# A change to a kernel

A Trainium2 kernel in raw Bass. Each change is traced through the code before it is run; then its result is given, and at the end why.

## The inputs

From the reference program:

~~~python
kernel_name = 'mk_gnn_preln_d1_gnn_r8_674e66'
~~~

The reference program's inputs, by name, type and shape:

~~~text
x: float32 [6250, 128]
src: int32 [200000]
dst: int32 [200000]
edge_attr_4: float32 [200000, 4]
L0_gnn_t_emb: float32 [512]
L0_gnn_c1_w1: float32 [260, 128]
L0_gnn_c1_b1: float32 [128]
L0_gnn_c1_g: float32 [128]
L0_gnn_c1_bt: float32 [128]
L0_gnn_c1_w2: float32 [128, 128]
L0_gnn_c1_b2: float32 [128]
L0_gnn_c2_w1: float32 [260, 128]
L0_gnn_c2_b1: float32 [128]
L0_gnn_c2_g: float32 [128]
L0_gnn_c2_bt: float32 [128]
L0_gnn_c2_w2: float32 [128, 128]
L0_gnn_c2_b2: float32 [128]
L0_gnn_tm_w: float32 [512, 128]
L0_gnn_tm_b: float32 [128]
L0_gnn_n1_g: float32 [128]
L0_gnn_n1_b: float32 [128]
L0_gnn_n2_g: float32 [128]
L0_gnn_n2_b: float32 [128]
L0_gnn_qw: float32 [128, 128]
L0_gnn_qb: float32 [128]
L0_gnn_kw: float32 [128, 128]
L0_gnn_kb: float32 [128]
L0_gnn_vw: float32 [128, 128]
L0_gnn_vb: float32 [128]
L0_gnn_ew: float32 [4, 8]
L0_gnn_eb: float32 [8]
L0_gnn_ow: float32 [128, 128]
L0_gnn_ob: float32 [128]
L0_gnn_an_g: float32 [128]
L0_gnn_an_b: float32 [128]
~~~

## The kernel

This version passes the check below. Parts that the changes do not touch are left out, as marked.

~~~python
from contextlib import ExitStack
import numpy as np
import concourse.bass as bass
from concourse import mybir
F32 = mybir.dt.float32
BF16 = mybir.dt.bfloat16
I32 = mybir.dt.int32
ALU = mybir.AluOpType
ACT = mybir.ActivationFunctionType
AX = mybir.AxisListType
P = 128
N_NODES, N_EDGES, D = 6250, 200000, 128
HEADS, GROUPS, ED, TD = 8, 8, 4, 512
HD = D // HEADS
GC = D // GROUPS
BLOCKS = -(-N_NODES // P)
NODES = BLOCKS * P
TILES = 4
SUPER = TILES * P
DEPTH = 4
ITERS = -(-N_EDGES // (DEPTH * SUPER))
SUPERS = DEPTH * ITERS
EDGES = SUPERS * SUPER
CHUNK = 7
CHUNKS = BLOCKS // CHUNK
WIN = P // HEADS
WINDOWS = NODES // WIN
# ... lines 28 to 32 left out
CC = CHUNK * D
NEG = -1e30
RANGE_AT = (0, 6, 12, 21)
RANGE_BITS = (6, 6, 9, 9)
# ... lines 37 to 39 left out
ROOT_STEPS = 8
PEN = 2.0 ** 50
assert CHUNKS * CHUNK == BLOCKS and TAB_P * 4 == SUPERS
def wait(eng, sem, value):
    if isinstance(value, int) and value <= 0:
        return
    eng.wait_ge(sem, value)
def hold(eng, sem, value, paced):
    if isinstance(value, int) and value <= 0:
        return
    eng.wait_ge(sem, value)
    eng.sem_inc(paced, 1)
def slots(eng, last_lag, body):
    def turn(i):
        for h in range(DEPTH):
            def stage(lag, h=h):
                back, r = divmod(h - lag, DEPTH)
                k = i + back
                if isinstance(k, int) and not 0 <= k < ITERS:
                    return None
                return DEPTH * k + r, r, k
            body(stage)
    tail = -(-last_lag // DEPTH)
    for i in range(tail + 1):
        turn(i)
    with eng.Fori(tail + 1, ITERS) as i:
        turn(i)
    for i in range(ITERS, ITERS + tail):
        turn(i)
def build(nc, io, out):
    ctx = ExitStack()
    with ctx:
        def sb(name, shape, dt=F32):
            return ctx.enter_context(nc.sbuf_tensor(name, shape, dt))
        live = []
        def sem(name):
            live.append(nc.alloc_semaphore(name))
            return live[-1]
# ... lines 78 to 81 left out
        def dram(name, shape, dt=F32):
            return nc.dram_tensor(name, shape, dt, kind="Internal").ap()
# ... lines 84 to 87 left out
        dst_digits = dram("dst_digits", [2, EDGES], BF16)
        ea_parts = dram("ea_parts", [9 * ED, EDGES], BF16)
# ... lines 90 to 93 left out
        ps = ctx.enter_context(nc.psum_tensor("ps", [P, 8, 512], F32))
        def bank(k):
            return ps[:, k, :]
        def banks(k, cols):
            return ps[:, k:k + 2, :].rearrange("p a b -> p (a b)")[:, 0:cols]
        ident, ident_b = sb("ident", [P, P]), sb("ident_b", [P, P], BF16)
        iota_row = sb("iota_row", [P, P])
        node_of = sb("node_of", [P, BLOCKS])
        win_node = sb("win_node", [P, WINDOWS + 1])
# ... lines 103 to 108 stand in the diff
        dst_parts = sb("dst_parts", [P, BLOCKS, 3, D], BF16)
        acc = sb("acc", [P, BLOCKS, ACC_W])
        hidden = sb("hidden", [P, BLOCKS, D])
        w_pair = [sb(f"w_pair{n}", [P, 2, D]) for n in range(2)]
        w_edge = [sb(f"w_edge{n}", [9 * ED, D], BF16) for n in range(2)]
        b1_row = [sb(f"b1_row{n}", [P, D]) for n in range(2)]
        w_qkv, b_qkv = sb("w_qkv", [P, 3, D]), [sb(f"b_qkv{r}", [P, D]) for r in range(3)]
# ... lines 116 to 122 left out
        def chain(eng, step, base):
            count = [0]
            def done(ins):
                count[0] += 1
                ins.then_inc(step, 1)
                eng.wait_ge(step, base + count[0])
            return done
        def split_parts(dve, done, rest, to):
            for part in range(3):
                done(dve.tensor_copy(to[part], rest))
                if part < 2:
                    done(dve.tensor_tensor(rest, rest, to[part], ALU.subtract))
        def root_steps(dve, v, y, t, p):
            a, b_, c, d = ROOT
            return (lambda: dve.tensor_scalar(v, v, EPS, None, ALU.add),
# ... lines 138 to 140 left out
                    lambda: dve.scalar_tensor_tensor(p, t, a, t, ALU.add, ALU.mult),
                    lambda: dve.scalar_tensor_tensor(p, p, b_, t, ALU.add, ALU.mult),
                    lambda: dve.scalar_tensor_tensor(p, p, c, t, ALU.add, ALU.mult),
                    lambda: dve.scalar_tensor_tensor(y, p, d, y, ALU.add, ALU.mult))
        st = ExitStack()
        pid_i = st.enter_context(nc.sbuf_tensor("pid_i", [P, 1], I32))
        pid_f = st.enter_context(nc.sbuf_tensor("pid_f", [P, 1], F32))
# ... lines 148 to 153 stand in the diff
        digit_i = st.enter_context(nc.sbuf_tensor("digit_i", [TAB_P, 2, 4 * SUPER], I32))
        digit_b = st.enter_context(nc.sbuf_tensor("digit_b", [TAB_P, 2, 4 * SUPER], BF16))
        rows_f = st.enter_context(nc.sbuf_tensor("rows_f", [TAB_P, 4, SUPER], F32))
        ends_f = st.enter_context(nc.sbuf_tensor("ends_f", [TAB_P, 4, 2], F32))
        ends_i = st.enter_context(nc.sbuf_tensor("ends_i", [TAB_P, 4, 2], I32))
        range_i = st.enter_context(nc.sbuf_tensor("range_i", [TAB_P, 4, 4], I32))
        range_f = st.enter_context(nc.sbuf_tensor("range_f", [TAB_P, 4, 4], F32))
        range_o = st.enter_context(nc.sbuf_tensor("range_o", [TAB_P, 4, 4], I32))
        word = st.enter_context(nc.sbuf_tensor("word", [TAB_P, 4], I32))
        cols_i = st.enter_context(nc.sbuf_tensor("cols_i", [P, SUPERS * TILES], I32))
        w_raw = st.enter_context(nc.sbuf_tensor("w_raw", [P, 8, D], F32))
        w_mean = st.enter_context(nc.sbuf_tensor("w_mean", [P, 8, GROUPS], F32))
        w_edge_f = st.enter_context(nc.sbuf_tensor("w_edge_f", [ED, 2, D], F32))
        w_edge_b = st.enter_context(nc.sbuf_tensor("w_edge_b", [ED, 2, 3, D], BF16))
        ea_f = acc[:, :, :].rearrange("p b c -> p (b c)")[:, 0:EA_COLS]
        ea_b = dst_parts[:, :, :, :].rearrange("p b k c -> p (b k c)").rearrange("p (a e) -> p a e", a=3)
        with st:
            iota_done, dst_in, weights_in, step = sem("iota_done"), sem("dst_in"), sem("weights_in"), sem("setup_step")
# ... lines 172 to 177 stand in the diff
                    pool.iota(pid_i[:, :], [[0, 1]], base=0, channel_multiplier=1).then_inc(iota_done, 1)
# ... lines 179 to 188 stand in the diff
                        w1 = io[f"L0_gnn_c{n + 1}_w1"]
                        for half in range(2):
                            sp.dma_start(w_raw[:, 4 * n + half, :], w1[half * D:(half + 1) * D, :]).then_inc(weights_in, 16)
                        sp.dma_start(w_raw[0:ED, 4 * n + 2, :], w1[2 * D:2 * D + ED, :]).then_inc(weights_in, 16)
                        sp.dma_start(w_raw[:, 4 * n + 3, :], row_vector(f"L0_gnn_c{n + 1}_b1")).then_inc(weights_in, 16)
                    for r, x in enumerate("qkv"):
                        sp.dma_start(w_qkv[:, r, :], io[f"L0_gnn_{x}w"]).then_inc(weights_in, 16)
# ... lines 196 to 199 left out
                    for d in range(2):
                        sp.dma_start(dst_digits[d, :].rearrange("(p e) -> p e", p=TAB_P), digit_b[:, d, :]).then_inc(digits_out, 16)
# ... lines 202 to 204 left out
                    sp.dma_start(ranges[:, :], ranges_d.rearrange("(a s) -> a s", a=1)).then_inc(ranges_in, 16)
                    sp.wait_ge(w_split, 10)
                    for n in range(2):
                        sp.dma_start(w_parts_d[n, :, :].rearrange("(p c) d -> c p d", c=ED), w_edge_b[:, n, :, :]).then_inc(w_out, 16)
                    sp.wait_ge(w_out, 32)
# ... lines 210 to 215 stand in the diff
                            row = ED * (3 * part + w_part)
# ... lines 217 to 222 stand in the diff
                def _(act):
                    act.wait_ge(ea_in, 16)
                    act.activation(ea_b[:, 0, :], ea_f, ACT.Copy).then_inc(ea_cut, 1)
                    for part in range(1, 3):
                        act.wait_ge(ea_left, part)
                        act.activation(ea_b[:, part, :], ea_f, ACT.Copy).then_inc(ea_cut, 1)
                @block.vector
                def _(dve):
                    count = [0]
                    def done(ins):
                        count[0] += 1
                        ins.then_inc(step, 1)
                        dve.wait_ge(step, count[0])
# ... lines 236 to 247 left out
                    ends = range_f[:, :, :].rearrange("p c (t e) -> p (c t) e", e=2)[:, :, 1]
                    done(dve.tensor_scalar(ends, ends, 1.0, None, ALU.add))
                    done(dve.tensor_copy(range_o[:, :, :], range_f[:, :, :]))
                    for n in range(1, 4):
                        done(dve.tensor_scalar(range_o[:, :, n], range_o[:, :, n], RANGE_AT[n], None, ALU.logical_shift_left))
# ... lines 253 to 259 stand in the diff
                    done(dve.tensor_copy(ident_b[:, :], ident[:, :]))
                    for part in range(1, 3):
                        dve.wait_ge(ea_cut, part)
                        dve.tensor_tensor(ea_f, ea_f, ea_b[:, part - 1, :], ALU.subtract).then_inc(ea_left, 1)
                    done(dve.tensor_copy(node_of[:, :], node_i[:, :]))
                    done(dve.tensor_copy(win_node[:, :], win_i[:, :]))
                    done(dve.tensor_scalar(lane_i[:, :], pid_i[:, :], WIN - 1, None, ALU.bitwise_and))
                    done(dve.tensor_copy(lane_f[:, :], lane_i[:, :]))
                    done(dve.tensor_scalar(win_node[:, :], win_node[:, :], lane_f[:, 0:1], None, ALU.add))
                    done(dve.tensor_scalar(digit_w[:, :], iota_row[0:2, :], 0.0, 1.0, ALU.mult, ALU.add))
                    done(dve.memset(digit_w[0:1, :], float(P)))
# ... lines 271 to 276 stand in the diff
                            w = w_raw[0:rows, 4 * n + r, :].rearrange("p (g c) -> p g c", c=GC)
                            mean = w_mean[0:rows, 4 * n + r, :]
                            to = (w_pair[n][:, 0, :], w_pair[n][:, 1, :], w_edge_f[:, n, :], b1_row[n][:, :])[r]
                            done(dve.tensor_reduce(mean, w, AX.X, ALU.add))
                            done(dve.tensor_scalar(mean, mean, -1.0 / GC, None, ALU.mult))
                            done(dve.tensor_tensor(to.rearrange("p (g c) -> p g c", c=GC), w,
                                                   mean.unsqueeze(2).to_broadcast([rows, GROUPS, GC]), ALU.add))
                    split = chain(dve, w_split, 0)
                    for n in range(2):
                        split_parts(dve, split, w_edge_f[:, n, :], [w_edge_b[:, n, part, :] for part in range(3)])
        with ExitStack() as st:
            def b(name, shape, dt=F32):
                return st.enter_context(nc.sbuf_tensor(f"ln_{name}", shape, dt))
            sq, mean = b("sq", [P, CHUNK, D]), b("mean", [P, CHUNK])
            var, rstd, root_t, root_p = (b(x, [P, BLOCKS]) for x in ("var", "rstd", "root_t", "root_p"))
            step, centred, squared, ready, kept, paced = (sem(f"ln_{n}") for n in ("step", "centred", "squared", "ready", "kept", "paced"))
            STEPS = 4
            with nc.Block() as block:
                @block.vector
                def _(dve):
                    dve.wait_ge(x_in, 16)
                    wide = lambda v: v.unsqueeze(2).to_broadcast([P, CHUNK, D])
# ... lines 299 to 312 left out
                    with dve.Fori(0, CHUNKS) as i:
                        blocks = bass.ds(CHUNK * i, CHUNK)
                        dve.scalar_tensor_tensor(hidden[:, blocks, :], hidden[:, blocks, :], 0.0, wide(rstd[:, blocks]),
                                                 ALU.max, ALU.mult).then_inc(ready, 1)
                @block.scalar
                def _(act):
                    with act.Fori(0, CHUNKS) as i:
                        hold(act, centred, i + 1, paced)
                        act.activation(sq[:, :, :], hidden[:, bass.ds(CHUNK * i, CHUNK), :], ACT.Square, scale=D ** -0.5).then_inc(squared, 1)
                @block.sync
                def _(sp):
                    sp.wait_ge(ready, CHUNKS)
                    sp.dma_start(resid.rearrange("(b p) c -> p b c", p=P), hidden[:, :, :]).then_inc(kept, 16)
                    sp.wait_ge(ea_out, 144)
        def project(tag, weights, biases, table, stores=()):
            n = len(weights)
            in_parts = n == 2
            with ExitStack() as st:
                def b(name, shape, dt=F32):
                    return st.enter_context(nc.sbuf_tensor(f"{tag}_{name}", shape, dt))
                stage, hT = b("stage", [P, CHUNK, D]), b("hT", [P, CC])
                rest = [b(f"rest{r}", [P, CHUNK, D]) for r in range(2 if in_parts else 1)]
# ... lines 335 to 340 left out
                parts = [banks(2 + 2 * r, CC).rearrange("p (k c) -> p k c", c=D) for r in range(n)]
# ... lines 342 to 346 left out
                with nc.Block() as block:
# ... lines 348 to 373 left out
                    def _(pe):
                        with pe.Fori(0, CHUNKS) as i:
                            pe.wait_ge(staged, i + 1)
                            for k in range(CHUNK):
                                last = pe.transpose(trans[:, k * D:(k + 1) * D], stage[:, k, :], ident[:, :])
                            last.then_inc(hT_ps, 1)
                            pe.wait_ge(hT_done, i + 1)
                            for r in range(n):
                                pe.wait_ge(part_free[r], i + 1)
                                for k in range(CHUNK):
                                    last = pe.matmul(parts[r][:, k, :], hT[:, k * D:(k + 1) * D], weights[r],
# ... lines 385 to 423 left out
        def span(eng, s):
            word = nc.values_load(ranges[0:1, bass.ds(s, 1)], engines=(ENGINES[eng],), min_val=0, max_val=2 ** 30 - 1,
                                  skip_runtime_bounds_check_because="made on the chip of dst, which lies in the nodes")
            part = lambda n, low, high: ((word >> RANGE_AT[n]) & (2 ** RANGE_BITS[n] - 1)).with_bounds(min_val=low, max_val=high)
# ... lines 428 to 436 left out
        def pairs(eng, ends, body, step=1):
# ... lines 438 to 445 left out
        def edge_sems(tag, names, loads):
            t = {x: sem(f"{tag}_{x}") for x in names}
            t.update({x: [sem(f"{tag}_{x}{r}") for r in range(DEPTH)] for x in loads})
            return t
# ... lines 450 to 460 left out
        def pick_act(act, S, picks, counters, ends, dst, apart, ready):
            reg, turn = counters
            def body(blk):
# ... lines 464 to 472 left out
        def pick_pe(pe, picks, counters, ends, to, rows):
            reg, turn = counters
            def body(blk):
# ... lines 476 to 478 left out
                for j in range(TILES):
                    for part in table:
                        names = picks.buffers[:, half, j * P:(j + 1) * P].rearrange("p a e -> p (a e)")
                        last = pe.matmul(to[:, j, :], names, part, start=False, stop=False, skip_group_check=True)
                last.then_inc(picks.used, 1)
# ... lines 484 to 487 left out
        class Scatter:
# ... lines 489 to 502 left out
            def names(self, dve, counters, before, ends, s, r, node_row):
                S, hot = self.S, self.hot[r % len(self.hot)]
                self.enter(dve, counters)
                def body(blk):
                    q = value(dve, counters[0], 1)
                    dve.wait_ge(S["sums"], value(dve, counters[1], 1) if len(counters) > 1 else q)
                    dve.tensor_tensor(hot[:, :, :], node_row[:, bass.ds(blk, 1), :].to_broadcast([P, TILES, P]),
                                      dst_cols[:, bass.ds(TILES * s, TILES)].unsqueeze(2).to_broadcast([P, TILES, P]),
                                      ALU.is_equal).then_inc(S["hot"], 1)
# ... lines 512 to 517 left out
            def add(self, dve, q, before):
# ... lines 519 to 526 left out
                dve.tensor_tensor(to, sums, to, ALU.add).then_inc(S["sums_free"], 1)
            def products(self, pe, counters, ends, r, vals, ready):
                S, g = self.S, r % len(self.hot)
                self.enter(pe, counters)
                def body(blk):
                    q = value(pe, counters[0], 1)
                    pe.wait_ge(*ready)
                    pe.wait_ge(S["hot"], q)
                    pe.wait_ge(S["sums_free"], (value(pe, counters[1], 1) if len(counters) > 1 else q) + 1)
                    for j in range(TILES):
                        last = pe.matmul(bank(SUMS[g])[:, 0:self.width], self.hot[g][:, j, :], vals[:, j, 0:self.width],
                                         start=(j == 0), stop=(j == TILES - 1))
# ... lines 539 to 545 stand in the diff
                pool.iota(node_row[:, :, :].bitcast(I32), [[P, BLOCKS], [1, P]], base=0, channel_multiplier=0).then_inc(made, 1)
            if dve:
                dve.wait_ge(made, 1)
                dve.tensor_copy(node_row[:, :, :], node_row[:, :, :].bitcast(I32)).then_inc(made, 1)
                dve.wait_ge(made, 2)
        def conv(tag, layer):
            with ExitStack() as st:
                def b(name, shape, dt=F32):
                    return st.enter_context(nc.sbuf_tensor(f"{tag}_{name}", shape, dt))
                def b2(name, shape, dt=F32):
                    return [b(f"{name}{g}", shape, dt) for g in range(2)]
                def deep(name, shape, dt=F32):
                    return [b(f"{name}{r}", shape, dt) for r in range(DEPTH)]
                idx, dst, ea = deep("idx", [P, TILES], I32), deep("dst", [P, SUPER]), deep("ea", [9 * ED, SUPER], BF16)
# ... lines 560 to 568 left out
                S = edge_sems(tag, ("affine_in", "nodes", "hot", "sums", "sums_free", "ones",
# ... lines 570 to 573 left out
                MSG, SHIFT = (0, 1, 2, 3), (4, 5)
                MESSAGE, SQUARE, VARIANCE, SCALE, ADD_BETA, SILU, SCATTER = 1, 2, 2, 4, 4, 5, 5
                grouped = [TILES * GROUPS, GC]
                BETA_STEPS = 9
                with nc.Block() as block:
                    @block.sync
                    def _(sp):
                        sp.dma_start(gamma[:, :], row_vector(f"L0_gnn_c{layer + 1}_g")).then_inc(S["affine_in"], 16)
                        sp.dma_start(beta[:, :], row_vector(f"L0_gnn_c{layer + 1}_bt")).then_inc(S["affine_in"], 16)
                        def body(stage):
                            s, r, k = stage(0)
                            hold(sp, S["rows_in"][r], 16 * TILES * k, S["sp_paced"])
                            sp.dma_start(idx[r][:, :], io["src_idx"][bass.ds(s, 1), :, :].rearrange("a p j -> (a p) j")).then_inc(S["idx_in"][r], 16)
                            hold(sp, S["picked"], s - (DEPTH - 1), S["sp_paced"])
                            sp.dma_start(dst[r][:, :], dst_rows[bass.ds(s, 1), :].to_broadcast([P, SUPER])).then_inc(S["dst_in"][r], 16)
                            hold(sp, S["message"], s - (DEPTH - 1), S["sp_paced"])
                            sp.dma_start(ea[r][:, :], ea_parts[:, bass.ds(s * SUPER, SUPER)]).then_inc(S["ea_in"][r], 16)
                        slots(sp, 0, body)
                    @block.gpsimd
                    def _(pool):
                        number_nodes(pool, None, node_row, S["nodes"])
                        def body(stage):
# ... lines 596 to 598 left out
                            for j in range(TILES):
                                pool.indirect_dma_start(
                                    rows[r][:, j, :], None, src_table,
                                    bass.IndirectOffsetOnAxis(idx[r][:, j:j + 1], 0)).then_inc(S["rows_in"][r], 16)
                        slots(pool, 0, body)
                    @block.tensor
                    def _(pe):
                        picked, scattered = picks.counters(pe), scatter.counters(pe)
                        kept = span_registers(pe, tag)
# ... lines 608 to 610 left out
                        def body(stage):
                            far = stage(SCATTER) and kept_span(pe, kept[stage(SCATTER)[1]])
                            near = stage(MESSAGE) and keep_span(pe, kept[stage(MESSAGE)[1]], span("pe", stage(MESSAGE)[0])[0])
                            if stage(MESSAGE):
# ... lines 615 to 617 left out
                                for p in range(3):
                                    last = pe.matmul(bank(MSG[r]).rearrange("p (j c) -> p j c", c=D), ident_b[:, :], rows[r][:, :, p * D:(p + 1) * D],
# ... lines 620 to 642 left out
                    def _(act):
                        picked = picks.counters(act)
                        act.sem_inc(picks.made, 1)
                        def body(stage):
# ... lines 647 to 725 left out
        def time_vector(tvec):
            with ExitStack() as st:
                def b(name, shape, dt=F32):
                    return st.enter_context(nc.sbuf_tensor(f"tv_{name}", shape, dt))
# ... lines 730 to 756 left out
        def node_update(tag, weight, bias, gain, shift, then):
# ... lines 758 to 760 left out
            with ExitStack() as st:
                def b(name, shape, dt=F32):
                    return st.enter_context(nc.sbuf_tensor(f"{tag}_{name}", shape, dt))
# ... lines 764 to 776 left out
                with nc.Block() as block:
# ... lines 778 to 869 left out
                    def _(pool):
                        if not attention:
                            pool.wait_ge(ready, 7)
                            with pool.Fori(0, CHUNKS) as i:
                                pool.wait_ge(held_done, i + 1)
                                pool.wait_ge(centred, i + 1)
                                pool.tensor_tensor(biased[:, :, :], row_of(bias_row), held[:, :, :].to_broadcast([P, CHUNK, D]), ALU.mult).then_inc(bias_done, 1)
                    @block.tensor
                    def _(pe):
                        pe.wait_ge(ready, 7)
                        with pe.Fori(0, CHUNKS) as i:
                            pe.wait_ge(staged, i + 1)
                            for k in range(CHUNK):
                                last = pe.transpose(trans[:, k * D:(k + 1) * D], stage[:, k, :], ident[:, :])
                            last.then_inc(flipped, 1)
                            pe.wait_ge(hT_done, i + 1)
                            for k in range(CHUNK):
                                last = pe.matmul(prod[:, k, :], hT[:, k, :], w[:, :], start=True, stop=True)
                            last.then_inc(product, 1)
                    @block.scalar
                    def _(act):
                        with act.Fori(0, CHUNKS) as i:
                            act.wait_ge(flipped, i + 1)
                            act.activation(flat(hT), trans, ACT.Copy).then_inc(hT_done, 1)
# ... lines 894 to 898 left out
        def logits_pass():
            with ExitStack() as st:
                def b(name, shape, dt=F32):
                    return st.enter_context(nc.sbuf_tensor(f"lg_{name}", shape, dt))
                def b2(name, shape, dt=F32):
# ... lines 904 to 929 stand in the diff
                                s, r, k = stage(0)
                                hold(sp, S["rows_in"][r], 16 * TILES * k, S["sp_paced"])
# ... lines 932 to 946 stand in the diff
                    def _(pool):
                        def body(stage):
                            s, r, k = stage(0)
                            hold(pool, S["idx_in"][r], 16 * (k + 1), S["pool_paced"])
                            hold(pool, S["prod"], s - (DEPTH - 1), S["pool_paced"])
                            hold(pool, S["v_out"][r], 16 * k, S["pool_paced"])
                            for j in range(TILES):
                                pool.indirect_dma_start(
                                    rows[r][:, j, :], None, kv_table,
                                    bass.IndirectOffsetOnAxis(idx[r][:, j:j + 1], 0)).then_inc(S["rows_in"][r], 16)
                        slots(pool, 0, body)
# ... lines 958 to 964 stand in the diff
                            if stage(PROJECT):
                                s, r, k = stage(PROJECT)
                                wait(pe, S["logits"], s - 1)
# ... lines 968 to 988 stand in the diff
                        seen, picked = counter(act, "lg_seen", 1), picks.counters(act)
                        act.sem_inc(picks.made, 1)
                        def body(stage):
                            win_ends = stage(TOP) and span("act", stage(TOP)[0])[1]
                            if stage(TOP):
                                s, r, k = stage(TOP)
                                def couple(w):
                                    q = value(act, seen, 1, WINDOWS * SUPERS)
                                    act.wait_ge(S["dst_again"], s + 1)
                                    for h in range(2):
                                        hold(act, S["top"], 2 * q - 1 + h, S["act_paced"])
# ... lines 1000 to 1011 stand in the diff
                            if stage(TOP):
                                act.wait_ge(S["far"], 2 * value(act, seen, 1, WINDOWS * SUPERS) - 2)
                                act.sem_inc(S["windows"], 1)
                        slots(act, TOP, body)
                    @block.vector
                    def _(dve):
                        seen, before = counter(dve, "lg_seen", 1), counter(dve, "lg_before", 0)
                        dve.sem_inc(picks.used, 2)
                        dve.sem_inc(S["top"], 2)
                        dve.sem_inc(S["top_kept"], 1)
# ... lines 1022 to 1025 left out
                        dve.memset(tops[:, :], NEG).then_inc(S["set"], 1)
                        dve.wait_ge(S["set"], 1)
                        def keep_top(q):
                            dve.wait_ge(S["top"], 2 * q)
                            to = tops[:, bass.ds(value(dve, before, 0, WINDOWS - 1), 2)]
                            dve.tensor_tensor(to, to, top[:, :], ALU.max).then_inc(S["top_kept"], 1)
                        def body(stage):
                            if stage(LOGIT):
                                s, r, k = stage(LOGIT)
                                dve.wait_ge(S["query"], s + 1)
                                dve.wait_ge(S["rows_in"][r], 16 * TILES * (k + 1))
                                dve.tensor_tensor(prod[:, :, :], bank(QUERY[r % 2]).rearrange("p (j c) -> p j c", c=D),
                                                  rows[r][:, :, 0:D], ALU.mult).then_inc(S["prod"], 1)
                            if stage(TOP + 1):
                                dve.wait_ge(S["top"], 2 * value(dve, seen, 1, WINDOWS * SUPERS))
                                dve.sem_inc(S["topped"], 1)
                            win_ends = stage(TOP) and span("dve", stage(TOP)[0])[1]
                            if stage(LOGIT):
# ... lines 1044 to 1054 stand in the diff
                                    q = value(dve, seen, 1, WINDOWS * SUPERS)
                                    keep_top(q)
                                    dve.wait_ge(S["spread"], s + 1)
# ... lines 1058 to 1072 stand in the diff
            with ExitStack() as st:
                quarter = WINDOWS // 4
                by_window = st.enter_context(nc.sbuf_tensor("by_window", [quarter, 4, WIN, HEADS], F32))
                by_block_max = st.enter_context(nc.sbuf_tensor("max_by_block", [P, BLOCKS, HEADS], F32))
                flipped, moved, written, loaded, step = (sem(f"max_{x}") for x in ("flipped", "moved", "written", "loaded", "step"))
                with nc.Block() as block:
                    @block.tensor
                    def _(pe):
                        for a in range(4):
                            last = pe.transpose(bank(0)[0:quarter, a * P:(a + 1) * P], tops[:, a * quarter:(a + 1) * quarter], ident[:, :])
                        last.then_inc(flipped, 1)
# ... lines 1084 to 1091 left out
                    def _(dve):
                        dve.wait_ge(flipped, 1)
                        for a in range(4):
                            last = dve.tensor_copy(by_window[:, a, :, :], bank(0)[0:quarter, a * P:(a + 1) * P].rearrange("w (h n) -> w n h", n=WIN))
                        last.then_inc(moved, 1)
# ... lines 1097 to 1102 left out
        def softmax_pass():
            with ExitStack() as st:
                def b(name, shape, dt=F32):
                    return st.enter_context(nc.sbuf_tensor(f"sm_{name}", shape, dt))
                def b2(name, shape, dt=F32):
                    return [b(f"{name}{g}", shape, dt) for g in range(2)]
                def deep(name, shape, dt=F32):
                    return [b(f"{name}{r}", shape, dt) for r in range(DEPTH)]
# ... lines 1111 to 1116 left out
                S = edge_sems("sm", ("set", "nodes", "picked", "hot", "sums", "sums_free", "sp_paced",
# ... lines 1118 to 1120 left out
                MAXIMUM, BELOW, LOAD_V, EXPONENT, WEIGHT, SCATTER = 1, 2, 2, 3, 4, 5
                with nc.Block() as block:
                    @block.sync
                    def _(sp):
                        def body(stage):
                            if stage(0):
                                s, r, k = stage(0)
                                hold(sp, S["picked"], s - (DEPTH - 1), S["sp_paced"])
                                sp.dma_start(dst[r][:, :], dst_rows[bass.ds(s, 1), :].to_broadcast([P, SUPER])).then_inc(S["dst_in"][r], 16)
# ... lines 1130 to 1138 left out
                    def _(pe):
                        picked, scattered = picks.counters(pe), scatter.counters(pe)
                        kept = span_registers(pe, "sm")
                        pe.wait_ge(S["set"], 1)
                        pe.matmul(bank(SUMS[0])[:, 0:ACC_W], hot[0][:, 0, :], vals[0][:, 0, :], start=True, stop=True).then_inc(S["sums"], 1)
                        def body(stage):
                            far = stage(SCATTER) and kept_span(pe, kept[stage(SCATTER)[1]])
# ... lines 1146 to 1149 left out
                            if stage(MAXIMUM):
# ... lines 1151 to 1156 left out
                                pe.matmul(maxima, digit_w[:, :], zeros[:, :], start=False, stop=True,
                                          skip_group_check=True).then_inc(S["maxima"], 1)
                        slots(pe, SCATTER, body)
                    @block.scalar
                    def _(act):
                        picked = picks.counters(act)
                        act.sem_inc(picks.made, 1)
                        def body(stage):
# ... lines 1165 to 1177 left out
                    def _(dve):
# ... lines 1179 to 1186 left out
                        def body(stage):
# ... lines 1188 to 1228 left out
        with nc.sbuf_tensor("logits", [P, SUPERS, TILES * HEADS], F32) as logits, \
                nc.sbuf_tensor("max_parts", [P, BLOCKS, 3, HEADS], BF16) as max_parts:
            with nc.sbuf_tensor("tops", [P, WINDOWS + 1], F32) as tops:
# ... lines 1232 to 1250 left out
    ea = np.zeros((EDGES, ED), a["edge_attr_4"].dtype)
# ... lines 1252 to 1259 left out
    io = {k[3:]: nc.dram_tensor(k, v.shape, mybir.dt.from_np(v.dtype), kind="ExternalInput").ap() for k, v in arrays.items()}
# ... lines 1261 to 1264 left out
~~~

## The check

Each version is built for the chip and then run in the instruction-level simulator with its race detector on. The run must end, and the outputs must be finite and agree with the reference within bounds. A version can fail by a data race, a semaphore race, a deadlock, NaN or inf, wrong values, a read of memory that it has not written, or a refusal by the build. The simulator fills memory that was never written with NaN and refuses most reads of bytes that still belong to an earlier tile.

## Change 1, to the kernel above

~~~diff
--- before.py
+++ after.py
@@ -103,6 +103,8 @@
         ranges = sb("ranges", [1, SUPERS], I32)
         dst_cols = sb("dst_cols", [P, SUPERS * TILES])
         digit_w = sb("digit_w", [2, P], BF16)
+        head_of = sb("head_of", [3 * HEADS, P], BF16)
+        w_bias = sb("w_bias", [9 * ED + 3, HEADS], BF16)
         neg_node = sb("neg_node", [P, BLOCKS])
         neg_win = sb("neg_win", [P, WINDOWS + 1])
         one_col = sb("one_col", [P, 1])
@@ -148,6 +150,13 @@
         iota_i = st.enter_context(nc.sbuf_tensor("iota_i", [P, P], I32))
         node_i = st.enter_context(nc.sbuf_tensor("node_i", [P, BLOCKS], I32))
         win_i = st.enter_context(nc.sbuf_tensor("win_i", [P, WINDOWS + 1], I32))
+        head_i = st.enter_context(nc.sbuf_tensor("head_i", [3 * HEADS, P], I32))
+        head_f = st.enter_context(nc.sbuf_tensor("head_f", [3 * HEADS, P], F32))
+        row_head = st.enter_context(nc.sbuf_tensor("row_head", [P, 1], F32))
+        bias_f = st.enter_context(nc.sbuf_tensor("bias_f", [ED, HEADS], F32))
+        bias_b = st.enter_context(nc.sbuf_tensor("bias_b", [ED, 3, HEADS], BF16))
+        const_f = st.enter_context(nc.sbuf_tensor("const_f", [1, HEADS], F32))
+        const_b = st.enter_context(nc.sbuf_tensor("const_b", [1, 3, HEADS], BF16))
         lane_i = st.enter_context(nc.sbuf_tensor("lane_i", [P, 1], I32))
         lane_f = st.enter_context(nc.sbuf_tensor("lane_f", [P, 1], F32))
         rows_i = st.enter_context(nc.sbuf_tensor("rows_i", [TAB_P, 4 * SUPER], I32))
@@ -172,6 +181,7 @@
             digits_out, ranges_out, ranges_in = sem("digits_out"), sem("ranges_out"), sem("ranges_in")
             rows_out, ea_in, ea_cut, ea_left, ea_out = (sem(x) for x in ("rows_out", "ea_in", "ea_cut", "ea_left", "ea_out"))
             w_split, w_out, w_edge_in, x_in = (sem(x) for x in ("w_split", "w_out", "w_edge_in", "x_in"))
+            bias_in, bias_split, bias_out = (sem(x) for x in ("bias_in", "bias_split", "bias_out"))
             with nc.Block() as block:
                 @block.gpsimd
                 def _(pool):
@@ -179,10 +189,13 @@
                     pool.iota(iota_i[:, :], [[1, P]], base=0, channel_multiplier=0).then_inc(iota_done, 1)
                     pool.iota(node_i[:, :], [[P, BLOCKS]], base=0, channel_multiplier=1).then_inc(iota_done, 1)
                     pool.iota(win_i[:, :], [[WIN, WINDOWS + 1]], base=0, channel_multiplier=0).then_inc(iota_done, 1)
+                    pool.iota(head_i[:, :], [[1, HEADS], [0, WIN]], base=0, channel_multiplier=0).then_inc(iota_done, 1)
                 @block.sync
                 def _(sp):
                     sp.dma_start(rows_i[:, :], io["dst_rows"].rearrange("(p c) e -> p (c e)", c=4)).then_inc(dst_in, 16)
                     sp.dma_start(cols_i[:, :], io["dst_cols"]).then_inc(dst_in, 16)
+                    sp.dma_start(bias_f[:, :], io["L0_gnn_ew"]).then_inc(bias_in, 16)
+                    sp.dma_start(const_f[:, :], io["L0_gnn_eb"].rearrange("(a n) -> a n", a=1)).then_inc(bias_in, 16)
                     sp.dma_start(hidden[:, :, :], io["x_rows"].rearrange("(b p) c -> p b c", p=P)).then_inc(x_in, 16)
                     sp.dma_start(ea_f, io["ea_rows"].rearrange("c (q e) -> (c q) e", q=EA_SPLIT)).then_inc(ea_in, 16)
                     for n in range(2):
@@ -210,6 +223,12 @@
                     for n in range(2):
                         for part in range(3):
                             sp.dma_start(w_edge[n][3 * ED * part:3 * ED * (part + 1), :], w_parts_d[n, :, :]).then_inc(w_edge_in, 16)
+                    sp.wait_ge(bias_split, 10)
+                    for part in range(3):
+                        for w_part in range(3):
+                            row = ED * (3 * part + w_part)
+                            sp.dma_start(w_bias[row:row + ED, :], bias_b[:, w_part, :]).then_inc(bias_out, 16)
+                        sp.dma_start(w_bias[9 * ED + part:9 * ED + part + 1, :], const_b[:, part, :]).then_inc(bias_out, 16)
                     sp.wait_ge(ea_cut, 3)
                     for part in range(3):
                         for w_part in range(3):
@@ -217,6 +236,7 @@
                             sp.dma_start(ea_parts[row:row + ED, :].rearrange("c (q e) -> (c q) e", q=EA_SPLIT), ea_b[:, part, :]).then_inc(ea_out, 16)
                     sp.wait_ge(rows_out, 16)
                     sp.wait_ge(digits_out, 32)
+                    sp.wait_ge(bias_out, 16 * 12)
                     sp.wait_ge(ranges_in, 16)
                     sp.wait_ge(w_edge_in, 96)
                 @block.scalar
@@ -253,7 +273,7 @@
                         done(dve.tensor_tensor(range_o[:, :, 0], range_o[:, :, 0], range_o[:, :, n], ALU.bitwise_or))
                     done(dve.tensor_copy(word[:, :], range_o[:, :, 0]))
                     done(dve.tensor_copy(dst_cols[:, :], cols_i[:, :]))
-                    dve.wait_ge(iota_done, 4)
+                    dve.wait_ge(iota_done, 5)
                     done(dve.tensor_copy(pid_f[:, :], pid_i[:, :]))
                     done(dve.tensor_copy(iota_row[:, :], iota_i[:, :]))
                     done(dve.tensor_scalar(ident[:, :], iota_row[:, :], pid_f[:, 0:1], None, ALU.is_equal))
@@ -271,6 +291,14 @@
                     done(dve.tensor_scalar(neg_node[:, :], node_of[:, :], -1.0, None, ALU.mult))
                     done(dve.tensor_scalar(neg_win[:, :], win_node[:, :], -PEN, None, ALU.mult))
                     done(dve.memset(one_col[:, :], 1.0))
+                    done(dve.tensor_scalar(lane_i[:, :], pid_i[:, :], HEADS - 1, None, ALU.bitwise_and))
+                    done(dve.tensor_copy(row_head[:, :], lane_i[:, :]))
+                    done(dve.tensor_copy(head_f[:, :], head_i[:, :]))
+                    done(dve.tensor_scalar(head_of[:, :], head_f[:, :], row_head[0:3 * HEADS, 0:1], None, ALU.is_equal))
+                    dve.wait_ge(bias_in, 32)
+                    split = chain(dve, bias_split, 0)
+                    split_parts(dve, split, bias_f[:, :], [bias_b[:, part, :] for part in range(3)])
+                    split_parts(dve, split, const_f[:, :], [const_b[:, part, :] for part in range(3)])
                     dve.wait_ge(weights_in, 224)
                     for n in range(2):
                         for r, rows in ((0, P), (1, P), (2, ED), (3, P)):
@@ -539,7 +567,7 @@
                     last.then_inc(S["sums"], 1)
                     self.step(pe, counters)
                 pairs(pe, ends, body)
-                pe.matmul(bank(self.spare)[:, 0:1], ident[:, :], ident[:, 0:1], start=True, stop=True).then_inc(S["vals_free"], 1)
+                pe.matmul(bank(self.spare)[:, 0:1], ident_b[:, :], ident_b[:, 0:1], start=True, stop=True).then_inc(S["vals_free"], 1)
         SUMS = (6, 7)
         def number_nodes(pool, dve, node_row, made):
             if pool:
@@ -904,26 +932,27 @@
                     return [b(f"{name}{g}", shape, dt) for g in range(2)]
                 def deep(name, shape, dt=F32):
                     return [b(f"{name}{r}", shape, dt) for r in range(DEPTH)]
-                idx, ea, digits = deep("idx", [P, TILES], I32), deep("ea", [ED + 1, SUPER]), deep("digits", [2, SUPER], BF16)
+                idx, ea, digits = deep("idx", [P, TILES], I32), deep("ea", [9 * ED + 3, SUPER], BF16), deep("digits", [2, SUPER], BF16)
                 rows = deep("rows", [P, TILES, 2 * D])
                 zeros = b("zeros", [2, SUPER], BF16)
                 picks = Picks("lg", b("pick", [P, 2, SUPER], BF16))
                 prod, dots = b("prod", [P, TILES, D]), b("dots", [P, TILES * HEADS])
-                lg, lg_wide = b2("lg", [P, TILES * HEADS]), b2("lg_wide", [P, TILES, P])
-                top, w_ea = b("top", [P, 2]), b("w_ea", [ED + 1, HEADS])
+                parts, rest = deep("parts", [P, TILES, 3, HEADS], BF16), b2("rest", [P, TILES, HEADS])
+                by_head = b2("by_head", [3 * HEADS, SUPER], BF16)
+                top = b("top", [P, 2])
                 spare = [acc[:, :, :].rearrange("p b c -> p (b c)")[:, n * SUPER:(n + 1) * SUPER] for n in range(DEPTH + 5)]
                 dst, masked, far, apart = spare[:DEPTH], spare[DEPTH:DEPTH + 2], spare[DEPTH + 2:DEPTH + 4], spare[DEPTH + 4]
-                S = edge_sems("lg", ("set", "weights", "sp_paced", "pool_paced", "act_paced",
-                                     "dve_paced", "dst_again", "query", "prod", "dots", "logits", "wide", "kept", "spread",
-                                     "far", "top", "top_kept", "windows", "topped"),
+                S = edge_sems("lg", ("set", "sp_paced", "pool_paced", "act_paced",
+                                     "dve_paced", "dst_again", "query", "prod", "dots", "logits", "first_part", "rest", "second_part", "parts",
+                                     "turned", "by_head", "spread", "far", "top", "top_kept", "windows", "topped"),
                               ("idx_in", "dst_in", "digits_in", "ea_in", "rows_in", "v_out"))
-                QUERY, EDGE, AGAIN, WIDE = (0, 1), (2, 3), (4, 5), (6, 7)
-                PROJECT, LOGIT, WIDEN, SPREAD, TOP = 1, 2, 3, 4, 5
+                QUERY, EDGE, TURNED, AGAIN, SPREAD_TO = (0, 1), 2, 3, (4, 5), (6, 7)
+                PROJECT, LOGIT, STORE_V, REST, PARTS, LOAD_DIGITS, TURN, SPREAD, TOP = 1, 2, 2, 3, 4, 4, 5, 6, 7
+                edge_bias = bank(EDGE)[:, 0:TILES * HEADS]
+                logits_of = lambda s: logits[:, bass.ds(s, 1), :].rearrange("p a (j h) -> p (a j) h", h=HEADS)
                 with nc.Block() as block:
                     @block.sync
                     def _(sp):
-                        sp.dma_start(w_ea[0:ED, :], io["L0_gnn_ew"]).then_inc(S["weights"], 16)
-                        sp.dma_start(w_ea[ED:ED + 1, :], io["L0_gnn_eb"].rearrange("(a n) -> a n", a=1)).then_inc(S["weights"], 16)
                         sp.wait_ge(S["set"], 1)
                         def body(stage):
                             if stage(0):
@@ -932,15 +961,17 @@
                                 sp.dma_start(idx[r][:, :], io["src_idx"][bass.ds(s, 1), :, :].rearrange("a p j -> (a p) j")).then_inc(S["idx_in"][r], 16)
                                 hold(sp, S["query"], s - (DEPTH - 1), S["sp_paced"])
                                 sp.dma_start(dst[r], dst_rows[bass.ds(s, 1), :].to_broadcast([P, SUPER])).then_inc(S["dst_in"][r], 16)
-                                sp.dma_start(ea[r][0:ED, :], io["ea_rows"][:, bass.ds(s * SUPER, SUPER)]).then_inc(S["ea_in"][r], 16)
-                            if stage(2):
-                                s, r, k = stage(2)
-                                hold(sp, S["dst_again"], s - (DEPTH - 1), S["sp_paced"])
-                                sp.dma_start(digits[r][:, :], dst_digits[:, bass.ds(s * SUPER, SUPER)]).then_inc(S["digits_in"][r], 16)
+                                sp.dma_start(ea[r][0:9 * ED, :], ea_parts[:, bass.ds(s * SUPER, SUPER)]).then_inc(S["ea_in"][r], 16)
+                            if stage(STORE_V):
+                                s, r, k = stage(STORE_V)
                                 hold(sp, S["rows_in"][r], 16 * TILES * (k + 1), S["sp_paced"])
                                 sp.dma_start(v_edges[bass.ds(s, 1), :, :].rearrange("a p (j c) -> (a p) j c", c=D),
                                              rows[r][:, :, D:2 * D]).then_inc(S["v_out"][r], 16)
-                        slots(sp, 2, body)
+                            if stage(LOAD_DIGITS):
+                                s, r, k = stage(LOAD_DIGITS)
+                                hold(sp, S["dst_again"], s - (DEPTH - 1), S["sp_paced"])
+                                sp.dma_start(digits[r][:, :], dst_digits[:, bass.ds(s * SUPER, SUPER)]).then_inc(S["digits_in"][r], 16)
+                        slots(sp, LOAD_DIGITS, body)
                         for r in range(DEPTH):
                             sp.wait_ge(S["v_out"][r], 16 * ITERS)
                     @block.gpsimd
@@ -958,7 +989,6 @@
                     @block.tensor
                     def _(pe):
                         picked = picks.counters(pe)
-                        pe.wait_ge(S["weights"], 32)
                         pe.wait_ge(S["set"], 1)
                         def body(stage):
                             near = stage(PROJECT) and span("pe", stage(PROJECT)[0])[0]
@@ -968,21 +998,27 @@
                                 pe.matmul(bank(QUERY[r % 2]), digit_w[:, :], zeros[:, :], start=True, stop=False, skip_group_check=True)
                                 pick_pe(pe, picks, picked, near, bank(QUERY[r % 2]).rearrange("p (j c) -> p j c", c=D), parts_of_dst)
                                 pe.wait_ge(S["ea_in"][r], 16 * (k + 1))
+                                wait(pe, S["logits"], s)
                                 for j in range(TILES):
-                                    last = pe.matmul(bank(EDGE[r % 2])[:, j * HEADS:(j + 1) * HEADS], ea[r][:, j * P:(j + 1) * P], w_ea[:, :],
-                                                     start=(j == 0), stop=(j == TILES - 1), skip_group_check=True)
+                                    last = pe.matmul(edge_bias[:, j * HEADS:(j + 1) * HEADS], ea[r][:, j * P:(j + 1) * P], w_bias[:, :],
+                                                     start=True, stop=True)
                                 last.then_inc(S["query"], 1)
+                            if stage(TURN):
+                                s, r, k = stage(TURN)
+                                pe.wait_ge(S["parts"], s + 1)
+                                wait(pe, S["by_head"], s)
+                                for j in range(TILES):
+                                    last = pe.matmul(bank(TURNED)[0:3 * HEADS, j * P:(j + 1) * P], parts[r][:, j, :, :].rearrange("p k h -> p (k h)"),
+                                                     ident_b[:, :], start=True, stop=True)
+                                last.then_inc(S["turned"], 1)
                             if stage(SPREAD):
                                 s, r, k = stage(SPREAD)
                                 wait(pe, S["windows"], s - 1)
                                 pe.wait_ge(S["digits_in"][r], 16 * (k + 1))
                                 pe.matmul(bank(AGAIN[r % 2]), digit_w[:, :], digits[r][:, :], start=True, stop=True).then_inc(S["dst_again"], 1)
-                                pe.wait_ge(S["wide"], s + 1)
+                                pe.wait_ge(S["by_head"], s + 1)
                                 wait(pe, S["topped"], s - 1)
-                                for j in range(TILES):
-                                    last = pe.matmul(bank(WIDE[r % 2])[:, j * P:(j + 1) * P], lg_wide[r % 2][:, j, :], ident[:, :],
-                                                     start=(j == 0), stop=(j == TILES - 1), skip_group_check=True)
-                                last.then_inc(S["spread"], 1)
+                                pe.matmul(bank(SPREAD_TO[r % 2]), head_of[:, :], by_head[r % 2][:, :], start=True, stop=True).then_inc(S["spread"], 1)
                         slots(pe, SPREAD, body)
                     @block.scalar
                     def _(act):
@@ -1000,12 +1036,20 @@
                                         act.activation(far[h], bank(AGAIN[r % 2]), ACT.Square, bias=neg_win[:, bass.ds(w + h, 1)], scale=PEN).then_inc(S["far"], 1)
                                     act.reg_add(seen, seen, 1)
                                 pairs(act, win_ends, couple, 2)
-                            if stage(WIDEN):
-                                s, r, k = stage(WIDEN)
-                                act.wait_ge(S["logits"], s + 1)
+                            if stage(REST):
+                                s, r, k = stage(REST)
+                                act.wait_ge(S["rest"], s + 1)
+                                act.activation(parts[r][:, :, 1, :], rest[r % 2][:, :, :], ACT.Copy).then_inc(S["second_part"], 1)
+                            if stage(LOGIT):
+                                s, r, k = stage(LOGIT)
+                                wait(act, S["turned"], s - (DEPTH - 1))
+                                hold(act, S["logits"], s + 1, S["act_paced"])
+                                act.activation(parts[r][:, :, 0, :], logits_of(s), ACT.Copy).then_inc(S["first_part"], 1)
+                            if stage(TURN):
+                                s, r, k = stage(TURN)
+                                act.wait_ge(S["turned"], s + 1)
                                 wait(act, S["spread"], s - 1)
-                                act.activation(lg_wide[r % 2][:, :, :].rearrange("p j (h n) -> p (j h) n", n=WIN),
-                                               lg[r % 2][:, :].unsqueeze(2).to_broadcast([P, TILES * HEADS, WIN]), ACT.Copy).then_inc(S["wide"], 1)
+                                act.activation(by_head[r % 2][:, :], bank(TURNED)[0:3 * HEADS, :], ACT.Copy).then_inc(S["by_head"], 1)
                             if stage(0):
                                 s, r, k = stage(0)
                                 pick_act(act, S, picks, picked, span("act", s)[0], dst[r], apart, (S["dst_in"][r], 16 * (k + 1)))
@@ -1044,11 +1088,19 @@
                                 s, r, k = stage(LOGIT)
                                 dve.wait_ge(S["prod"], s + 1)
                                 dve.tensor_reduce(dots[:, :], prod[:, :, :].rearrange("p j (h c) -> p (j h) c", c=HD), AX.X, ALU.add).then_inc(S["dots"], 1)
+                            if stage(REST):
+                                s3, r3, k3 = stage(REST)
+                                dve.wait_ge(S["first_part"], s3 + 1)
+                                wait(dve, S["second_part"], s3 - 1)
+                                dve.tensor_tensor(rest[r3 % 2][:, :, :], logits_of(s3), parts[r3][:, :, 0, :], ALU.subtract).then_inc(S["rest"], 1)
+                            if stage(LOGIT):
                                 dve.wait_ge(S["dots"], s + 1)
-                                wait(dve, S["kept"], s - 1)
-                                wait(dve, S["wide"], s - 1)
-                                dve.scalar_tensor_tensor(lg[r % 2][:, :], dots[:, :], HD ** -0.5, bank(EDGE[r % 2])[:, 0:TILES * HEADS],
-                                                         ALU.mult, ALU.add).then_inc(S["logits"], 1)
+                                dve.scalar_tensor_tensor(logits[:, bass.ds(s, 1), :].rearrange("p a c -> p (a c)"), dots[:, :], HD ** -0.5,
+                                                         edge_bias, ALU.mult, ALU.add).then_inc(S["logits"], 1)
+                            if stage(PARTS):
+                                s4, r4, k4 = stage(PARTS)
+                                dve.wait_ge(S["second_part"], s4 + 1)
+                                dve.tensor_tensor(parts[r4][:, :, 2, :], rest[r4 % 2][:, :, :], parts[r4][:, :, 1, :], ALU.subtract).then_inc(S["parts"], 1)
                             if stage(TOP):
                                 s, r, k = stage(TOP)
                                 def couple(w):
@@ -1058,15 +1110,11 @@
                                     dve.wait_ge(S["top_kept"], q + 1)
                                     for h in range(2):
                                         hold(dve, S["far"], 2 * q - 1 + h, S["dve_paced"])
-                                        dve.tensor_tensor_reduce(masked[h], bank(WIDE[r % 2]), far[h], 1.0, NEG,
+                                        dve.tensor_tensor_reduce(masked[h], bank(SPREAD_TO[r % 2]), far[h], 1.0, NEG,
                                                                  ALU.subtract, ALU.max, top[:, h:h + 1]).then_inc(S["top"], 1)
                                     dve.reg_mov(before, w)
                                     dve.reg_add(seen, seen, 1)
                                 pairs(dve, win_ends, couple, 2)
-                            if stage(LOGIT):
-                                s, r, k = stage(LOGIT)
-                                dve.wait_ge(S["logits"], s + 1)
-                                dve.tensor_copy(logits[:, bass.ds(s, 1), :].rearrange("p a c -> p (a c)"), lg[r % 2][:, :]).then_inc(S["kept"], 1)
                         slots(dve, TOP + 1, body)
                         keep_top(value(dve, seen, 1, WINDOWS * SUPERS))
         def node_maxima():
~~~

### Trace

1. Hunks in order.
- Persistent `head_of` [24,128] and `w_bias` [39,8], both BF16.
- Setup scratch `head_i` through `const_b`.
- Semaphores `bias_in`, `bias_split`, `bias_out`.
- A fifth iota; two loads; twelve stores into `w_bias`, with a wait for 16 * 12.
- `iota_done` threshold 4 becomes 5; new vector steps build `head_of` and split the bias.
- `products` uses `ident_b` for its closing matmul.
- `logits_pass`: `ea` becomes [39,512] BF16; `parts`, `rest`, `by_head` replace `lg`, `lg_wide`, `w_ea`. Banks: QUERY 0,1; EDGE 2; TURNED 3; AGAIN 4,5; SPREAD_TO 6,7. Lags: LOGIT 2, REST 3, PARTS 4, TURN 5, SPREAD 6, TOP 7. Semaphores `weights`, `wide`, `kept` go.

2. Setup counts. `bias_in` receives 16 from each of two loads, and the vector waits for 32. `split_parts` makes three copies and two subtractions, so two calls give 10, matching `sp.wait_ge(bias_split, 10)`. Stores: three parts, each three plus one, is 12, matching `16 * 12`. The sync queue waits on `w_split` before `bias_split`; the vector produces bias first and needs nothing from sync's later stores. `iota_done` has five increments and a wait for 5. Any literal waits on `step` in the left-out sync lines would be unmoved only if they count earlier steps; the new `done` calls come after the tables and `one_col`, so earlier counts keep their meaning.

3. Values of `head_of`. The pattern `[[1, HEADS], [0, WIN]]` gives 8*16 = 128 columns with value column // 16. `row_head` is partition & 7. Row k*8+h therefore holds 1 on columns 16h..16h+15. `lane_i` is rewritten, but its earlier reader was closed by `done`. Every new chained vector step waits on its predecessor; the Trainium skill's vector page says that the DRAIN after every vector op does not by itself make a same-engine read after a write safe.

4. Values of `w_bias`. Row `ED * (3 * part + w_part)` carries weight part `w_part`; `ea_parts` at the same row carries edge part `part`. All nine products are covered. Rows 36, 37, 38 carry the constant's three parts and need ones in `ea`.

5. Who writes `ea[r][36:39]`? The load covers only `ea[r][0:9 * ED, :]`. The old tile likewise loaded only 0:ED and had one extra row, so ones are written before `set`, in lines 1022 to 1025, which are left out and unchanged. A form covering the whole tile serves both shapes; a form naming row ED alone would leave rows 36 to 38 unwritten. The printed lines do not decide this. Sync and tensor engines both wait on `set` before the loads and matmuls, so order is sound.

6. Shapes on the tensor engine. Edge bias: [39,128] by [39,8], BF16, out [128,8]. Turn: `parts` [128,24] by `ident_b` [128,128], out [24,128] in bank 3, four column blocks. Spread: [24,128] by [24,512], one bank. Output row 16h+n is the sum of three parts of head h, the old (h n) layout. Repeated `start=True` clears the bank's bits, but not data, and no group accumulates over several matmuls, so the PSUM page of the Trainium skill leaves the earlier columns intact.

7. Is one EDGE bank safe? The PE waits `S["logits"], s` before writing s, so item s-1 has been read. At slot t the PE projects t-1 and needs t-1 logits, made by vector slot t for t-2. That vector item needs `query` t-1, given in PE slot t-1. Before it, vector REST of t-3 needs `first_part` t-2, made by scalar slot t-1. No cycle here.

8. Scalar slot t in order: TOP t-7, REST t-3, LOGIT t-2, TURN t-5, pick t. TOP needs vector slot t to reach its own TOP. Vector before that waits `first_part` for t-3 (scalar slot t-1), `second_part` for t-4 (scalar slot t-1), and `spread` for t-7 (PE slot t-1): all earlier. Scalar REST needs `rest` t-2, issued before vector TOP. Scalar LOGIT needs logits t-1, also before vector TOP. Scalar TURN needs PE TURN of t-5 in slot t, whose projection needs picks of t-1, made at scalar slot t-1, and vector logits t-2. `parts` for t-5 came in vector slot t-1. No cycle.

9. PE SPREAD of t-6 needs `by_head` for t-6 (scalar slot t-1), `windows` t-7 (scalar slot t-1), and `topped` t-7, incremented by vector slot t for t-8 ahead of anything that depends on that spread. Digits for t-6 were loaded at sync slot t-2, whose hold needs `dst_again` for t-10. Closed.

10. Buffer reuse, item 8. `parts[0]` was used by item 4: scalar waits `turned` 5, so item 4 was consumed. Part 1 follows on the same queue; part 2 waits `second_part`. `rest[0]`: item 8 waits `second_part` 7, so scalar read item 6. The vector's own PARTS read of item 6 was in the previous slot, and the intervening self wait on `prod` orders it. `by_head[0]` waits `spread` 7, so item 6 is done. TURNED waits `by_head` 8, so item 7 is copied out. `digits[0]` waits `dst_again` 5.

11. Same-engine reads. Vector writes `logits`, then a slot later reads it behind `first_part`, which scalar raised after waiting on `logits`. PARTS reads `rest` behind `second_part`. Overwriting `dots` follows the `prod` self wait. The removed `kept` wait guarded `lg`, now gone.

12. First and last trips. Tails: sync ceil(4/4) = 1, tensor 2, scalar 2, vector 2. In-loop stages start with k at least 1, so subtractions stay positive; static turns skip through `wait` and `hold`. All stages drain for 392 items.

13. Variables and space. In the vector body, REST uses `s3`, so the following LOGIT still sees its own `s`. In the pass, `ea` shrinks by 4 KiB and `lg_wide` frees 4 KiB against about 3 KiB added. Setup growth is about 1 KiB.

14. Numerics. Three BF16 parts of an fp32 logit sum back in fp32 PSUM to within rounding; all nine weight products are kept. `ident_b` in `products` feeds only a spare column.

15. Weighing. No printed line yields a race or cycle. The riskiest access is the single EDGE bank, closed by `wait(pe, S["logits"], s)`; the remaining doubt is the unseen fill of the ones rows. The forecast is a pass.

Verdict before the run: it passes the check (chance of passing: 85 in 100).

### Result

The version passed the check. It also gave the right result on a Trainium2 chip.

## Why change 1 passed

A near version failed with a data race:

~~~text
PsumBankConflict: PSUM bank conflict (core 0): DVE READ(ps) and the earlier PE WRITE(ps) both use PSUM bank 2, partitions 0-31, and nothing orders them: the earlier instruction is PE instruction #22614 and engine DVE is only synchronized with PE instructions through #22597.
Prior Instruction I-10827 :  PE Matmult out=[dt.float32@ps_set+1080:[[4096, 128], [1, 8]]] in=[dt.bfloat16@w_bias_set:[[8, 39], [1, 8]], dt.bfloat16@lg_ea1_set+384:[[512, 39], [1, 128]]] start_tensor_calc=True stop_tensor_calc=True tile_size=(64, 128) tile_position=(0, 0)  update:S[lg_query]++1
[cut]
~~~

From that version to this one:

~~~diff
--- before.py
+++ after.py
@@ -949,5 +949,5 @@
                 QUERY, EDGE, TURNED, AGAIN, SPREAD_TO = (0, 1), 2, 3, (4, 5), (6, 7)
                 PROJECT, LOGIT, STORE_V, REST, PARTS, LOAD_DIGITS, TURN, SPREAD, TOP = 1, 2, 2, 3, 4, 4, 5, 6, 7
-                edge_bias = lambda r: bank(EDGE)[:, r % 2 * TILES * HEADS:(r % 2 + 1) * TILES * HEADS]
+                edge_bias = bank(EDGE)[:, 0:TILES * HEADS]
                 logits_of = lambda s: logits[:, bass.ds(s, 1), :].rearrange("p a (j h) -> p (a j) h", h=HEADS)
                 with nc.Block() as block:
@@ -999,6 +999,7 @@
                                 pick_pe(pe, picks, picked, near, bank(QUERY[r % 2]).rearrange("p (j c) -> p j c", c=D), parts_of_dst)
                                 pe.wait_ge(S["ea_in"][r], 16 * (k + 1))
+                                wait(pe, S["logits"], s)
                                 for j in range(TILES):
-                                    last = pe.matmul(edge_bias(r)[:, j * HEADS:(j + 1) * HEADS], ea[r][:, j * P:(j + 1) * P], w_bias[:, :],
+                                    last = pe.matmul(edge_bias[:, j * HEADS:(j + 1) * HEADS], ea[r][:, j * P:(j + 1) * P], w_bias[:, :],
                                                      start=True, stop=True)
                                 last.then_inc(S["query"], 1)
@@ -1096,5 +1097,5 @@
                                 dve.wait_ge(S["dots"], s + 1)
                                 dve.scalar_tensor_tensor(logits[:, bass.ds(s, 1), :].rearrange("p a c -> p (a c)"), dots[:, :], HD ** -0.5,
-                                                         edge_bias(r), ALU.mult, ALU.add).then_inc(S["logits"], 1)
+                                                         edge_bias, ALU.mult, ALU.add).then_inc(S["logits"], 1)
                             if stage(PARTS):
                                 s4, r4, k4 = stage(PARTS)
~~~

The place most easily broken is the shared PSUM bank 2. EDGE went from banks `(2, 3)` to the single bank 2, which the PE writes for item s while the DVE may still read it for item s-1.

At the top of PROJECT, `wait(pe, S["logits"], s - 1)` proves only that items through s-2 were read. That sufficed in the starting kernel, where alternate items used different banks. Here `wait(pe, S["logits"], s)` stands before the edge matmuls, so the read of item s-1 has ended. In the other direction the DVE waits `S["query"], s + 1`.

The near version lacked that wait and gave alternate items different columns through `edge_bias(r)`. Its PE write is at element 1080, which is 1024 + 32 + 24: bank 2, the odd half, j = 3, from `lg_ea1`. The message reports bank 2, partitions 0-31, and a DVE read synchronized only through #22597, before PE #22614. The read is likely that of the preceding even item; the message does not print it.

The deciding rule is on the Trainium skill's PSUM page and in the message: two engines conflict by bank and quadrant, even at disjoint columns. The chip run gave the right result. The near version on a chip is not run.

The trace in hindsight. The forecast was right. Step 7 decided it: with `wait(pe, S["logits"], s)`, PE slot t needs t-1 logits, which vector slot t supplies from item t-2 without a cycle. 

Step 5 left open who writes ones into rows 36 to 38 of `ea`, and step 2 left open literal waits on `step`; both rest on left-out lines. The pass shows that neither fails the check.

Step 7 argued from item s-1 having been read, and did not say that separate columns of bank 2 would still conflict.

To carry over. When buffers that alternated between two PSUM banks are merged into one, recheck the writer's wait: it must cover the other engine's last read of any column in that bank and quadrant, and must close no cycle.
